# A change to a kernel

A Trainium2 kernel in Tile for eight cores. Each change is traced through the code before it is run; then its result is given, and at the end why.

## The inputs

From the reference program:

~~~python
kernel_name = 'mk_adj_preln_d2_adj_r2_8a7747'
~~~

The reference program's inputs, by name, type and shape, before any split over the cores:

~~~text
x: bfloat16 [1354, 128]
adj: bfloat16 [1354, 1354]
L0_gnn_weight: bfloat16 [128, 128]
L0_gnn_bias: bfloat16 [128]
L1_gnn_Wq: bfloat16 [1024, 128]
L1_gnn_Wk: bfloat16 [1024, 128]
L1_gnn_Wv: bfloat16 [1024, 128]
L1_gnn_Wo: bfloat16 [128, 1024]
~~~

## The kernel

This version passes the check below.

~~~python
import math
import concourse.bass as bass
from concourse import mybir, bass_isa
from concourse.masks import make_identity
BF = mybir.dt.bfloat16
F32 = mybir.dt.float32
AF = mybir.ActivationFunctionType
OP = mybir.AluOpType
AX = mybir.AxisListType
ET = mybir.EngineType
N = 1354
D = 128
H = 8
NT = 11
TAIL = N - 128 * (NT - 1)
HPC = 16
GPC = HPC * N
R = 170
GP = R * 128
QC = 452
AC = 339
ATMAX = 0.5 * math.log(1.996 / 0.004)
SCALE = D ** -0.5
QKMAX = 20.0
QKLIM = (QKMAX / SCALE) ** 2
SUMLO, SUMHI = math.exp(-5.0), math.exp(30.0)
def input_shard_spec():
    return {}
def tsz(t):
    return 128 if t < NT - 1 else TAIL
def kernel(tc, ins, outs):
    nc = tc.nc
    x, adj = ins["x"], ins["adj"]
    W, bias = ins["L0_gnn_weight"], ins["L0_gnn_bias"]
    Wo = ins["L1_gnn_Wo"]
    out = outs[0]
    V_, S_, P_, T_ = nc.vector, nc.scalar, nc.gpsimd, nc.tensor
    pid = nc.sync.partition_id()
    r0 = nc.sync.snap(pid * 169 + (pid // 4), min_val=0, max_val=1184)
    off = nc.sync.snap((pid % 4) * 32, min_val=0, max_val=96)
    off_p = (nc.gpsimd.partition_id() % 4) * 32
    LH = HPC - 1
    LP = (LH * N) % 128
    lp = nc.vector.snap((nc.vector.partition_id() % 4) * 32 + LP, min_val=LP, max_val=LP + 96)
    off_a = (nc.scalar.partition_id() % 4) * 32
    import contextlib
    with contextlib.ExitStack() as es:
        cs = es.enter_context(tc.sbuf_pool(name="cs", bufs=1))
        ps = es.enter_context(tc.psum_pool(name="ps", bufs=2))
        dr = es.enter_context(tc.tile_pool(name="dr", bufs=1, space=bass.MemoryType.DRAM))
        es2 = contextlib.ExitStack()
        pr = es2.enter_context(tc.sbuf_pool(name="pr", bufs=1))
        def pS(dtype=F32):
            if dtype is F32:
                return ps.tile([128, 3, 512], F32, name="S", tag="S")
            return ps.tile([128, 3072], BF, name="Sb", tag="S")
        def pA(dtype=F32):
            if dtype is F32:
                return ps.tile([128, 512], F32, name="A", tag="A")
            return ps.tile([128, 1024], BF, name="Ab", tag="A")
        es.enter_context(tc.manual_schedule(engines={ET.PE, ET.Activation, ET.DVE, ET.Pool, ET.SP}))
        xo = cs.tile([128, 2, D], BF, name="xo")
        V_.memset(xo[:], 0.0)
        Ws = cs.tile([128, D], BF, name="Ws")
        nc.scalar.dma_start(out=Ws[:], in_=W[:, :])
        brow = cs.tile([128, D], BF, name="brow")
        nc.scalar.dma_start(out=brow[:], in_=bias[:].partition_broadcast(128))
        wraw = {}
        def load_w(nm, eng):
            w = pr.tile([128, H, D], BF, name="w" + nm)
            pat = "(h j) d -> j h d" if nm == "v" else "(j h) d -> j h d"
            eng.dma_start(out=w[:], in_=ins["L1_gnn_W" + nm][:, :].rearrange(pat, h=H))
            wraw[nm] = w
        load_w("k", nc.scalar)
        load_w("q", nc.scalar)
        S_.preload_act_table_set("natural_log_exp_and_others")
        nc.sync.dma_start(out=xo[:, 0, :], in_=x[bass.ds(r0, 128), :])
        nc.sync.dma_start(out=xo[0:42, 1, :], in_=x[bass.ds(r0 + 128, 42), :])
        ao = pr.tile([128, 2, N], BF, name="ao")
        nc.sync.dma_start(out=ao[:, 0, :], in_=adj[bass.ds(r0, 128), :])
        nc.sync.dma_start(out=ao[0:42, 1, :], in_=adj[bass.ds(r0 + 128, 42), :])
        ad = pr.tile([128, NT, N], BF, name="ad")
        for c0 in range(0, N, 384):
            c1 = min(c0 + 384, N)
            nc.sync.dma_start(out=ad[:, 0:10, c0:c1], in_=adj[0:1280, c0:c1].rearrange("(t p) m -> p t m", p=128))
            nc.sync.dma_start(out=ad[0:TAIL, 10, c0:c1], in_=adj[1280:N, c0:c1])
        ident = cs.tile([128, 128], BF, name="ident")
        make_identity(nc, ident[:])
        hp = cs.tile([128, 4], F32, name="hp")
        P_.memset(hp[:], 0.5)
        xt = cs.tile([128, 2, D + 2], BF, name="xt")
        P_.memset(xt[:], 0.0)
        sup = cs.tile([128, 2, D], F32, name="sup")
        P_.memset(sup[:], 0.0)
        lnb = cs.tile([128, 1], F32, name="lnb")
        P_.memset(lnb[:], -20.0 * math.log(2.0))
        eps = cs.tile([128, 1], F32, name="eps")
        P_.memset(eps[:], 1e-5)
        wo = cs.tile([128, 128, H], BF, name="wo")
        qT = cs.tile([128, HPC, QC], BF, name="qT")
        kT = cs.tile([128, HPC, N], BF, name="kT")
        E = cs.tile([128, NT, 3 * QC], BF, name="E")
        mcol = cs.tile([128, 1], F32, name="mcol")
        bnd = cs.tile([128, 8], F32, name="bnd")
        Vt = cs.tile([128, HPC, NT, 32], BF, name="Vt")
        P_.memset(E[:, :, N:], 1.0)
        P_.memset(qT[:, :, 450:452], 0.0)
        dq0 = {nm: dr.tile([H, 24 * 128], BF, name="d0" + nm) for nm in "qk"}
        dv0 = dr.tile([24 * 128, H], BF, name="dv0")
        dq = {nm: dr.tile([H, GP], BF, name="d" + nm) for nm in "qk"}
        dvn = dr.tile([GP, H], BF, name="dvn")
        dO = dr.tile([18, GP + 96], BF, name="dO")
        drow = dr.tile([8, D], BF, name="drow")
        mrow = cs.tile([1, 4], F32, name="mrow")
        P_.memset(mrow[:], 0.0)
        P_.memset(mrow[:, 0:1], 1.0)
        P_.memset(mcol[:], 1.0)
        fill = cs.tile([18, 128], BF, name="fill")
        P_.memset(fill[:], 0.0)
        P_.memset(bnd[:], 0.0)
        dm = dr.tile([4, 1], F32, name="dm")
        nc.sync.dma_start(out=dm[:, :].rearrange("a b -> b a"), in_=mrow[:])
        nc.sync.dma_start(out=mcol[0:1, :], in_=dm[bass.ds(pid % 4, 1), :])
        nc.sync.dma_start(out=dO[:, 0:96], in_=fill[:, 0:96])
        nc.sync.dma_start(out=dO[:, 96 + GPC:GP + 96], in_=fill[:, 0:GP - GPC])
        nc.sync.dma_start(out=dO[0:9, 96 + LH * N:96 + LH * N + 1408].rearrange("e (k f) -> e k f", f=128),
                          in_=fill[0:9, :].unsqueeze(1).to_broadcast([9, 11, 128]))
        for c in (3, 7):
            nc.sync.dma_start(out=drow[c:c + 1, :], in_=fill[0:1, :])
        def late_setup():
            P_.memset(Vt[:], 0.0)
            P_.memset(Vt[:, :, :, 8:9], 1.0)
        _c = [0]
        def col(n=2, dt=F32):
            _c[0] += 1
            return cs.tile([128, n], dt, name=f"c{_c[0]}")
        def div(o, a, b):
            q = col(a.shape[1])
            V_.reciprocal(q[:], b[:])
            V_.tensor_mul(o[:], a[:], q[:])
        blocks = ((0, 128), (128, R))
        junk = cs.tile([128, D], F32, name="junk")
        junk2 = cs.tile([128, D], F32, name="junk2")
        bn2, bnv, bt, b0, b1, bth, bf_, y2, y21, zc = [col(1) for _ in range(10)]
        V_.scalar_tensor_tensor(junk2[:], brow[:], 1.0, brow[:], OP.mult, OP.mult, accum_out=bn2[:])
        P_.tensor_tensor(bnv[:], bn2[:], hp[:, 0:1], OP.pow)
        P_.tensor_scalar_max(bnv[:], bnv[:], 1e-15)
        st = cs.tile([128, 2, 6], F32, name="st")
        mv = cs.tile([128, 2, 2], F32, name="mv")
        g = cs.tile([128, 2, D], BF, name="g")
        for b in range(2):
            V_.bn_stats(st[:, b, :], xo[:, b, :])
        for b in range(2):
            V_.bn_aggr(mv[:, b, :], st[:, b, :])
        for b in range(2):
            V_.tensor_scalar(g[:, b, :], xo[:, b, :], mv[:, b, 0:1], 0.0, OP.subtract, OP.max)
        ve, rve, sg, xn2, r, xn = [col() for _ in range(6)]
        V_.tensor_scalar_add(ve[:], mv[:, :, 1], 1e-5)
        V_.reciprocal(rve[:], ve[:])
        pW = pA(BF)
        T_.transpose(pW[:, 0:128], Ws[:], ident[:])
        WT = cs.tile([128, D], BF, name="WT")
        S_.activation(WT[:], pW[:, 0:128], AF.Copy)
        S_.activation(bt[:], bnv[:], AF.Exp, scale=-2.0)
        pg = pA(BF)
        for b in range(2):
            T_.transpose(pg[:, b * 128:b * 128 + 128], g[:, b, :], ident[:])
        gT = cs.tile([128, 256], BF, name="gT")
        V_.tensor_copy(gT[:], pg[:, 0:256])
        for b in range(2):
            S_.activation(junk[:], g[:, b, :], AF.Square, accum_out=sg[:, b:b + 1])
        Gp = pA()
        for b in range(2):
            T_.matmul(Gp[:, 160 * b:160 * b + 128], lhsT=gT[:, b * 128:b * 128 + 128], rhs=WT[:], start=True, stop=True)
        P_.tensor_tensor(r[:], rve[:], hp[:, 0:2], OP.pow)
        V_.tensor_mul(xn2[:], sg[:], rve[:])
        V_.tensor_scalar(b0[:], bt[:], -1.0, 1.0, OP.mult, OP.add)
        V_.tensor_scalar_add(b1[:], bt[:], 1.0)
        V_.tensor_scalar_max(xn2[:], xn2[:], 1e-30)
        P_.tensor_tensor(xn[:], xn2[:], hp[:, 0:2], OP.pow)
        gq = col()
        for b in range(2):
            S_.activation(junk[:], Gp[:, 160 * b:160 * b + 128], AF.Square, accum_out=gq[:, b:b + 1])
        div(bth, b0, b1)
        V_.tensor_scalar_min(bth[:], bth[:], 0.996)
        mxn2, mxn, imx, dh2, k0 = [col() for _ in range(5)]
        V_.tensor_mul(mxn2[:], gq[:], rve[:])
        V_.tensor_scalar_max(mxn2[:], mxn2[:], 1e-30)
        P_.tensor_tensor(mxn[:], mxn2[:], hp[:, 0:2], OP.pow)
        load_w("v", nc.gpsimd)
        div(bf_, bth, bnv)
        V_.tensor_mul(y2[:], bth[:], bth[:])
        hbr = cs.tile([128, D], F32, name="hbr")
        V_.tensor_scalar_mul(hbr[:], brow[:], bf_[:])
        V_.tensor_scalar_add(y21[:], y2[:], 1.0)
        aoT = pr.tile([128, 16, R], BF, name="aoT")
        ao_p = []
        def ao_flip(b):
            p = pS(BF)
            pv = p[:].rearrange("p (t c) -> p t c", c=256)
            kk = (128, 42)[b]
            for c in range(8):
                m0 = 169 * c + c // 4 + 128 * b
                T_.transpose(pv[0:kk, c, 0:128], ao[:, 0, m0:m0 + kk], ident[:])
                T_.transpose(pv[0:kk, c, 128:R], ao[0:42, 1, m0:m0 + kk], ident[0:42, 0:42])
            ao_p.append(pv)
        ao_flip(0)
        def artanh2(src, cap):
            nd, ln, o = col(4), col(4), col()
            V_.tensor_scalar(nd[:, 0:2], src, cap, 1.0, OP.min, OP.add)
            V_.tensor_scalar(nd[:, 2:4], src, cap, 1.0, OP.min, OP.subtract)
            V_.tensor_scalar_mul(nd[:, 2:4], nd[:, 2:4], -1.0)
            S_.activation(ln[:], nd[:], AF.Ln)
            V_.tensor_sub(o[:], ln[:, 0:2], ln[:, 2:4])
            return o
        at1 = artanh2(xn[:], 0.99999988)
        div(k0, at1, xn)
        s2, tt, t1, t0, al, k1 = [col() for _ in range(6)]
        V_.tensor_mul(s2[:], mxn[:], k0[:])
        S_.activation(tt[:], s2[:], AF.Exp, scale=-1.0)
        zb = cs.tile([128, 1], BF, name="zb")
        V_.scalar_tensor_tensor(junk2[:], WT[:], 1.0, hbr[:], OP.mult, OP.mult, accum_out=zc[:])
        V_.reciprocal(imx[:], mxn[:])
        V_.tensor_copy(zb[:], zc[:])
        for b in range(2):
            T_.matmul(Gp[:, 160 * b + 128:160 * b + 129], lhsT=gT[:, b * 128:b * 128 + 128], rhs=zb[:], start=True, stop=True,
                      skip_group_check=True)
        ao_flip(1)
        V_.tensor_scalar(t0[:], tt[:], -1.0, 1.0, OP.mult, OP.add)
        V_.tensor_scalar_add(t1[:], tt[:], 1.0)
        div(al, t0, t1)
        V_.tensor_scalar_min(al[:], al[:], 0.996)
        dsrc = Gp[:, 0:320].rearrange("p (b c) -> p b c", c=160)[:, :, 128]
        V_.scalar_tensor_tensor(dh2[:], dsrc, 2.0, r[:], OP.mult, OP.mult)
        V_.tensor_mul(k1[:], imx[:], dh2[:])
        xy2, x2, Ap, Q, q_, P1, u_, w_, den, rd, rd2, am = [col() for _ in range(12)]
        V_.tensor_mul(xy2[:], al[:], k1[:])
        V_.tensor_mul(x2[:], al[:], al[:])
        V_.tensor_mul(am[:], al[:], imx[:])
        V_.tensor_scalar_add(Ap[:], xy2[:], y21[:])
        V_.tensor_scalar(Q[:], x2[:], -1.0, 1.0, OP.mult, OP.add)
        V_.scalar_tensor_tensor(q_[:], x2[:], y2[:], xy2[:], OP.mult, OP.add)
        V_.tensor_mul(P1[:], Ap[:], al[:])
        V_.tensor_mul(u_[:], Ap[:], xy2[:])
        V_.tensor_scalar(den[:], q_[:], 1.0, 1e-15, OP.add, OP.max)
        V_.tensor_mul(P1[:], P1[:], P1[:])
        V_.scalar_tensor_tensor(w_[:], Q[:], y2[:], u_[:], OP.mult, OP.add)
        V_.reciprocal(rd[:], den[:])
        V_.tensor_mul(w_[:], w_[:], Q[:])
        V_.tensor_mul(rd2[:], rd[:], rd[:])
        h2, hn, ac, bc, ihn, ra = [col() for _ in range(6)]
        V_.tensor_add(h2[:], P1[:], w_[:])
        V_.tensor_mul(h2[:], h2[:], rd2[:])
        V_.tensor_scalar_max(h2[:], h2[:], 1e-30)
        def warm(n):
            p = pA()
            for _ in range(n):
                T_.matmul(p[:, 0:512], lhsT=ident[:], rhs=ao[:, 0, 0:512], start=True, stop=True)
        def e_step(t):
            m = tsz(t)
            p = pS(BF)
            for n in range(NT):
                k = tsz(n)
                T_.transpose(p[0:m, n * 128:n * 128 + k], ad[0:k, n, t * 128:t * 128 + m], ident[0:k, 0:k])
            S_.activation(E[0:m, t, 0:N], p[0:m, 0:N], AF.Exp, scale=2.0)
        S_.activation(aoT[:, 0:8, :], ao_p[0][:, 0:8, 0:R], AF.Copy)
        S_.activation(hn[:], h2[:], AF.Ln, scale=float(2.0 ** 40))
        S_.activation(hn[:], hn[:], AF.Exp, scale=0.5, bias=lnb[:])
        V_.tensor_mul(ac[:], Ap[:], am[:])
        V_.tensor_mul(rd2[:], r[:], rd[:])
        V_.tensor_mul(ac[:], ac[:], rd2[:])
        V_.tensor_mul(bc[:], Q[:], rd[:])
        V_.tensor_scalar_mul(ac[:], ac[:], 0.5)
        V_.tensor_scalar_mul(bc[:], bc[:], 0.5)
        at2_ = artanh2(hn[:], 0.996)
        e_step(0)
        V_.reciprocal(ihn[:], hn[:])
        V_.tensor_mul(ra[:], at2_[:], ihn[:])
        V_.tensor_mul(ac[:], ac[:], ra[:])
        V_.tensor_mul(xt[:, :, D], bc[:], ra[:])
        for b, (c0, c1) in enumerate(blocks):
            V_.tensor_scalar_mul(xt[0:c1 - c0, b, 0:D], Gp[0:c1 - c0, 160 * b:160 * b + 128], ac[0:c1 - c0, b:b + 1])
        xe = cs.tile([128, 8, 2 * (D + 2)], BF, name="xe")
        with tc.collective(replica_groups=[list(range(8))], shared_outs=[xe[:]], sems=1) as cc:
            (recv,) = cc.sems
            cc.remote_dma_broadcast_einops(xe[:], xt[:].rearrange("p b f -> p (b f)"), remote_sem=recv,
                                           repeat="R p f -> S p R f")
            nc.gpsimd.dma_start(out=wo[:], in_=Wo[:, :].rearrange("o (j h) -> o j h", h=H))
            cc.wait_inc(recv, 16, acquire=[xe[:]])
        wT = {}
        def flip(nm):
            w = pr.tile([128, H * 128], BF, name="wT" + nm)
            p = pA(BF)
            for h in range(H):
                T_.transpose(p[:, h * 128:h * 128 + 128], wraw[nm][:, h, :], ident[:])
            V_.tensor_copy(w[:], p[:])
            wT[nm] = w
        V_.tensor_copy(aoT[0:42, 8:16, :], ao_p[1][0:42, 0:8, 0:R])
        e_step(1)
        e_step(2)
        flip("k")
        flip("q")
        warm(4)
        sp = pA()
        xv = xe[:].rearrange("p c (b f) -> p c b f", b=2)
        for b, (c0, c1) in enumerate(blocks):
            i_ = 0
            for bb in range(2):
                for c in range(8):
                    kk = 128 if bb == 0 else (42 if c in (3, 7) else 41)
                    T_.matmul(sp[0:c1 - c0, 160 * b:160 * b + D + 1], lhsT=aoT[0:kk, 8 * bb + c, c0:c1],
                              rhs=xv[0:kk, c, bb, 0:D + 1], start=(i_ == 0), stop=(i_ == 15))
                    i_ += 1
        spc = col()
        for b, n_ in ((0, 128), (1, 42)):
            V_.tensor_copy(spc[0:n_, b:b + 1], sp[0:n_, 160 * b + D:160 * b + D + 1])
        for b, n_ in ((0, 128), (1, 42)):
            V_.scalar_tensor_tensor(sup[0:n_, b, :], hbr[0:n_, :], spc[0:n_, b:b + 1], sp[0:n_, 160 * b:160 * b + D],
                                    OP.mult, OP.add)
        s4, n4 = col(4), col(4)
        for b in range(2):
            S_.activation(junk[:], sup[:, b, :], AF.Square, accum_out=s4[:, b:b + 1])
        rsu = cs.tile([128, 2, D], F32, name="rsu")
        for b in range(2):
            V_.scalar_tensor_tensor(junk2[:], sup[:, b, :], 0.0, sup[:, b, :], OP.max, OP.mult, accum_out=s4[:, 2 + b:3 + b])
        V_.tensor_scalar_max(rsu[:], sup[:], 0.0)
        V_.tensor_scalar_max(s4[:], s4[:], 1e-30)
        P_.tensor_tensor(n4[:], s4[:], hp[:], OP.pow)
        late_setup()
        flip("v")
        e_step(3)
        warm(2)
        e_step(4)
        warm(2)
        f2, n2, c2, tq, u0, u1, i4 = [col() for _ in range(7)]
        V_.reciprocal(i4[:], n4[:, 0:2])
        V_.scalar_tensor_tensor(f2[:], n4[:, 0:2], ATMAX, i4[:], OP.min, OP.mult)
        V_.tensor_mul(n2[:], f2[:], n4[:, 2:4])
        V_.tensor_scalar_max(n2[:], n2[:], 1e-15)
        S_.activation(tq[:], n2[:], AF.Exp, scale=-2.0)
        e_step(5)
        warm(2)
        e_step(6)
        warm(2)
        V_.reciprocal(c2[:], n2[:])
        V_.tensor_mul(c2[:], c2[:], f2[:])
        V_.tensor_scalar(u0[:], tq[:], -1.0, 1.0, OP.mult, OP.add)
        V_.tensor_scalar_add(u1[:], tq[:], 1.0)
        div(u0, u0, u1)
        V_.scalar_tensor_tensor(c2[:], u0[:], 0.996, c2[:], OP.min, OP.mult)
        x1 = cs.tile([128, 2, D], F32, name="x1")
        for b in range(2):
            V_.scalar_tensor_tensor(x1[:, b, :], rsu[:, b, :], c2[:, b:b + 1], xo[:, b, :], OP.mult, OP.add)
        x1m = cs.tile([128, 2, D], F32, name="x1m")
        st2 = cs.tile([128, 2, 6], F32, name="st2")
        mv2 = cs.tile([128, 2, 2], F32, name="mv2")
        h1 = cs.tile([128, 2, D], BF, name="h1")
        rst = col(2)
        for b in range(2):
            V_.bn_stats(st2[:, b, :], x1[:, b, :])
        for b in range(2):
            V_.bn_aggr(mv2[:, b, :], st2[:, b, :])
        S_.activation(rst[:], mv2[:, :, 1], AF.Ln, bias=eps[:])
        S_.activation(rst[:], rst[:], AF.Exp, scale=-0.5)
        e_step(7)
        for b in range(2):
            V_.tensor_scalar(h1[:, b, :], x1[:, b, :], mv2[:, b, 0:1], rst[:, b:b + 1], OP.subtract, OP.mult)
        h1T = cs.tile([128, R], BF, name="h1T")
        warm(2)
        p = pA(BF)
        T_.transpose(p[:, 0:128], h1[:, 0, :], ident[:])
        T_.transpose(p[:, 128:R], h1[0:42, 1, :], ident[0:42, 0:42])
        V_.tensor_scalar_max(h1T[:], p[:, 0:R], 0.0)
        gsq = []
        def qkv(nm, b, split):
            c0, c1 = blocks[b]
            n_ = c1 - c0
            sb = pr.tile([128, H, 128], BF, name="qkvsb", bufs=6)
            dst = sb[0:n_, :, :].rearrange("p a b -> p (a b)")
            if split:
                pp = pS()
                ph = [pp[0:n_, 0, :], pp[0:n_, 1, :]]
            else:
                ph = [pA()[0:n_, :], pA()[0:n_, :]]
            for hf in range(2):
                T_.matmul(ph[hf], lhsT=h1T[:, c0:c1], rhs=wT[nm][:, hf * 512:hf * 512 + 512], start=True, stop=True)
            for hf in range(2):
                if split and hf == 0:
                    S_.activation(dst[:, 0:512], ph[0], AF.Copy)
                else:
                    V_.tensor_copy(dst[:, hf * 512:hf * 512 + 512], ph[hf])
            return nm, b, sb, n_, dst
        def put0(nm, sb, eng):
            if nm == "v":
                eng.dma_start(out=dv0[:, :].rearrange("(r j) h -> r (j h)", j=128), in_=sb[0:24].rearrange("r h j -> r (h j)"))
            else:
                eng.dma_start(out=dq0[nm][:, :].rearrange("h (r j) -> r h j", j=128), in_=sb[0:24])
        def put(nm, b, sb, n_, dst):
            c0, c1 = blocks[b]
            if nm == "v":
                nc.sync.dma_start(out=dvn[c0 * 128:c1 * 128, :].rearrange("(r j) h -> r (j h)", j=128), in_=dst)
                return
            nc.sync.dma_start(out=dq[nm][:, :].rearrange("h (r j) -> r h j", j=128)[c0:c1], in_=sb[0:n_])
            sqt = cs.tile([128, H, 128], BF, name="sqt", bufs=4)
            P_.tensor_mul(sqt[0:n_], sb[0:n_], sb[0:n_])
            gsq.append((n_, sqt))
        def load_heads(nm, d0, d1, eng):
            src = dq0 if d1 <= 2 else dq
            n_ = d1 - d0
            o_ = off if eng is nc.sync else off_a
            hv = src[nm][:, bass.ds(o_ + d0 * N, n_ * N)].rearrange("h (D n) -> h D n", n=N)
            for gi in range(3):
                if nm == "k":
                    eng.dma_start(out=kT[32 * gi:32 * gi + H, d0:d1, :], in_=hv)
                else:
                    w_ = QC if gi < 2 else 450
                    eng.dma_start(out=qT[32 * gi:32 * gi + H, d0:d1, 0:w_], in_=hv[:, :, gi * QC:gi * QC + w_])
        def load_v(hd, eng=nc.sync, o_=off):
            for t0_, n_ in ((0, 1280), (1280, TAIL)):
                src = (dv0 if hd < 2 else dvn)[bass.ds(o_ + (hd * N + t0_), n_), :]
                if t0_ == 0:
                    eng.dma_start(out=Vt[:, hd, 0:10, 0:H], in_=src.rearrange("(t m) h -> m t h", m=128))
                else:
                    eng.dma_start(out=Vt[0:TAIL, hd, 10, 0:H], in_=src)
        ka = qkv("k", 0, True)
        put0("k", ka[2], nc.sync)
        qa = qkv("q", 0, True)
        put0("q", qa[2], nc.scalar)
        va = qkv("v", 0, False)
        e_step(8)
        put0("v", va[2], nc.scalar)
        load_heads("k", 0, 2, nc.sync)
        load_heads("q", 0, 2, nc.sync)
        kb_ = qkv("k", 1, False)
        e_step(9)
        qb_ = qkv("q", 1, False)
        e_step(10)
        vb_ = qkv("v", 1, False)
        load_v(0)
        load_v(1)
        for it in (ka, kb_, qa, qb_, va, vb_):
            put(*it)
        load_heads("k", 2, 16, nc.sync)
        load_heads("q", 2, 16, nc.sync)
        P_.tensor_scalar_mul(x1m[:, 0, :], x1[:, 0, :], mcol[:])
        woT = cs.tile([128, H, D], BF, name="woT")
        def flip_wo(h0):
            p = pA(BF)
            for h in range(h0, h0 + 4):
                T_.transpose(p[:, (h - h0) * 128:(h - h0) * 128 + 128], wo[:, :, h], ident[:])
            V_.tensor_copy(woT[:, h0:h0 + 4, :].rearrange("p a b -> p (a b)"), p[:, 0:512])
        rsel = cs.tile([128, 1], F32, name="rsel")
        P_.memset(rsel[:], 0.0)
        for c in range(4):
            P_.affine_select(out=rsel[:], in_=rsel[:], pattern=[[0, 1]], compare_op=OP.not_equal, fill=1.0,
                             base=-(32 * c + 8), channel_multiplier=1)
        flag = cs.tile([1, 1], mybir.dt.int32, name="flag")
        def bound_qk(i):
            n_, sqt = gsq[i]
            p = pA()
            for h in range(H):
                T_.matmul(p[0:n_, 0:128], lhsT=ident[0:n_, 0:n_], rhs=sqt[0:n_, h, :], start=(h == 0), stop=(h == H - 1))
                if h == 3:
                    yield
            V_.reduce_max(bnd[0:n_, i:i + 1], p[0:n_, 0:128], axis=AX.X)
        def bound_sum(ot):
            V_.reduce_max(bnd[:, 4:5], ot[:], axis=AX.X)
            V_.tensor_reduce(bnd[:, 5:6], ot[:], axis=AX.X, op=OP.min)
            V_.tensor_scalar(bnd[:, 4:5], bnd[:, 4:5], SUMHI, rsel[:], OP.is_gt, OP.mult)
            V_.tensor_scalar(bnd[:, 5:6], bnd[:, 5:6], SUMLO, rsel[:], OP.is_lt, OP.mult)
        def bound_flag():
            bal = cs.tile([128, 8], F32, name="bal")
            P_.partition_all_reduce(bal[:], bnd[:], channels=128, reduce_op=bass_isa.ReduceOp.max)
            yield
            b3 = cs.tile([1, 4], F32, name="b3")
            V_.tensor_tensor(b3[:, 0:1], bal[0:1, 0:1], bal[0:1, 2:3], OP.max)
            V_.tensor_tensor(b3[:, 1:2], bal[0:1, 1:2], bal[0:1, 3:4], OP.max)
            V_.tensor_mul(b3[:, 0:1], b3[:, 0:1], b3[:, 1:2])
            V_.tensor_single_scalar(b3[:, 0:1], b3[:, 0:1], QKLIM, OP.is_ge)
            V_.tensor_tensor(b3[:, 1:2], bal[0:1, 4:5], bal[0:1, 5:6], OP.max)
            V_.tensor_tensor(flag[:], b3[:, 0:1], b3[:, 1:2], OP.max)
            yield
        es2.close()
        wk = es.enter_context(tc.sbuf_pool(name="wk", bufs=3, reuse_waits="tile"))
        fl = {}
        dvh = dr.tile([H, N], BF, name="dvh")
        def slow_path():
            for hd in range(HPC):
                hb = hd * N
                nc.sync.dma_start(out=dvh[:, :].rearrange("h m -> m h"), in_=dvn[bass.ds(off + hb, N), :],
                                  allow_slow_non_contiguous=True)
                kh = [wk.tile([128, N], BF, name=f"fk{h}", bufs=1) for h in range(H)]
                share = ["oi0", "oi1", "oT0", "oT1", "ev0", "ev1", "fv6", "fv7"]
                vh = [wk.tile([128, N], BF, name=f"fv{h}", tag=share[h], bufs=1) for h in range(H)]
                for h in range(H):
                    nc.sync.dma_start(out=kh[h][:], in_=dq["k"][h, bass.ds(off + hb, N)].partition_broadcast(128))
                    nc.sync.dma_start(out=vh[h][:], in_=dvh[h, :].partition_broadcast(128))
                for n in range(NT):
                    k = tsz(n)
                    qb = wk.tile([128, H], BF, name="fqb", bufs=1)
                    nc.sync.dma_start(out=qb[0:k], in_=dq["q"][:, bass.ds(off + hb + n * 128, k)].rearrange("h n -> n h"),
                                      allow_slow_non_contiguous=True)
                    qf = wk.tile([128, H], F32, name="fqf", bufs=1)
                    V_.tensor_copy(qf[0:k], qb[0:k])
                    ar = wk.tile([128, N], BF, name="far", tag="pe", bufs=3)
                    nc.sync.dma_start(out=ar[0:k], in_=adj[n * 128:n * 128 + k, :])
                    sc = wk.tile([128, N], F32, name="fsc", bufs=1)
                    V_.tensor_scalar_mul(sc[0:k], ar[0:k], 2.0 / SCALE)
                    for h in range(H):
                        V_.scalar_tensor_tensor(sc[0:k], kh[h][0:k], qf[0:k, h:h + 1], sc[0:k], OP.mult, OP.add)
                    mx = wk.tile([128, 1], F32, name="fmx", bufs=1)
                    V_.reduce_max(mx[0:k], sc[0:k], axis=AX.X)
                    V_.tensor_scalar_mul(mx[0:k], mx[0:k], -SCALE)
                    pb = wk.tile([128, N], BF, name="fpb", tag="pe", bufs=3)
                    S_.activation(pb[0:k], sc[0:k], AF.Exp, scale=SCALE, bias=mx[0:k])
                    of = wk.tile([128, 9], F32, name="fof", bufs=1)
                    for h in range(H):
                        V_.scalar_tensor_tensor(sc[0:k], pb[0:k], 1.0, vh[h][0:k], OP.mult, OP.mult,
                                                accum_out=of[0:k, h:h + 1])
                    V_.reduce_sum(of[0:k, 8:9], pb[0:k], axis=AX.X)
                    ob = wk.tile([128, 9], BF, name="fob", bufs=1)
                    V_.tensor_copy(ob[0:k], of[0:k])
                    nc.sync.dma_start(out=dO[9:18, hb + 96 + n * 128:hb + 96 + n * 128 + k].rearrange("e n -> n e"), in_=ob[0:k],
                                      allow_slow_non_contiguous=True)
        def guard():
            f = nc.values_load(flag[:], engines=[ET.DVE, ET.Activation, ET.SP], min_val=0, max_val=1)
            with tc.If(f > 0, preferred_fallthrough_block=False):
                slow_path()
        every = {}
        nb = wk.tile([64, D], BF, name="nb", bufs=1)
        P_.memset(nb[:], 0.0)
        x1n = wk.tile([64, D], F32, name="x1n", bufs=1)
        yc = wk.tile([12, D], F32, name="yc", bufs=1)
        ot2 = wk.tile([128, 2, 384], BF, name="ot2", bufs=1)
        P_.memset(ot2[:, 1, :], 0.0)
        halves = [out[1 + 677 * hf:677 + 677 * hf, :].rearrange("(c r) d -> r c d", r=169) for hf in range(2)]
        def spread(nm, src, n_):
            ev = wk.tile([n_, 8, D], BF, name=nm, bufs=1)
            with tc.collective(replica_groups=[list(range(8))], shared_outs=[ev[:]], sems=1) as cc:
                (recv,) = cc.sems
                cc.remote_dma_broadcast_einops(ev[:], src, remote_sem=recv, repeat="R p f -> S p R f")
                cc.wait_inc(recv, 16, acquire=[ev[:]])
            return ev
        def project(b):
            n_ = 128 if b == 0 else 42
            fs = nc.sync.value_load(flag[:], min_val=0, max_val=1)
            dv = dO[bass.ds(fs * 9, 9), bass.ds(96 - off, GP)].rearrange("e (r j) -> r e j", j=128)
            oi = wk.tile([128, 9, 128], BF, name=f"oi{b}", bufs=1)
            if b == 0:
                nc.sync.dma_start(out=oi[:], in_=dv[0:128])
            else:
                nc.sync.dma_start(out=oi[0:42], in_=dv[128:170])
            yield
            p = pA(BF)
            T_.transpose(p[:, 0:n_], oi[0:n_, 8, :], ident[0:n_, 0:n_])
            rc = wk.tile([128, 128], F32, name=f"rc{b}", bufs=1)
            V_.tensor_scalar_max(rc[:, 0:n_], p[:, 0:n_], 1e-36)
            V_.reciprocal(rc[:, 0:n_], rc[:, 0:n_])
            yield
            oT = wk.tile([128, H, 128], BF, name=f"oT{b}", bufs=1)
            for h0 in (0, 4):
                p = pA(BF)
                for h in range(h0, h0 + 4):
                    T_.transpose(p[:, (h - h0) * 128:(h - h0) * 128 + n_], oi[0:n_, h, :], ident[0:n_, 0:n_])
                V_.tensor_mul(oT[:, h0:h0 + 4, 0:n_], p[:, 0:512].rearrange("p (h r) -> p h r", h=4)[:, :, 0:n_],
                              rc[:, 0:n_].unsqueeze(1).to_broadcast([128, 4, n_]))
                yield
            p = pA()
            for h in range(H):
                T_.matmul(p[0:n_, 0:D], lhsT=oT[:, h, 0:n_], rhs=woT[:, h, :], start=(h == 0), stop=(h == H - 1))
                if h == 3:
                    yield
            ys = wk.tile([128, D], BF, name=f"ys{b}", bufs=1)
            if b == 0:
                V_.tensor_add(ys[0:n_], p[0:n_, 0:D], x1m[:, 0, :])
                ev = spread("ev0", ys[:], 128)
                for hf in range(2):
                    nc.sync.dma_start(out=halves[hf][0:127], in_=ev[1:128, 4 * hf:4 * hf + 4, :])
                    nc.sync.dma_start(out=out[677 * hf:677 * hf + 1, :].unsqueeze(1), in_=ev[0:1, 4 * hf:4 * hf + 1, :])
                    nc.sync.dma_start(out=drow[4 * hf:4 * hf + 3, :].unsqueeze(0), in_=ev[0:1, 4 * hf + 1:4 * hf + 4, :])
                nc.sync.dma_start(out=nb[41:42, :], in_=drow[bass.ds(pid, 1), :])
            else:
                V_.tensor_add(x1n[0:42], x1[0:42, 1, :], nb[0:42])
                yf = wk.tile([42, D], F32, name="yf", bufs=1)
                V_.tensor_add(yf[:], p[0:42, 0:D], x1n[0:42])
                V_.tensor_copy(ys[0:30], yf[0:30])
                nc.sync.dma_start(out=yc[:], in_=yf[30:42, :])
                ev = spread("ev1", ys[0:30], 30)
                for hf in range(2):
                    nc.sync.dma_start(out=halves[hf][127:157], in_=ev[:, 4 * hf:4 * hf + 4, :])
            yield
        def finish_last(a):
            V_.tensor_copy(ot2[:, 0, :], a[:, 0:384])
            p = pA(BF)
            for c in range(3):
                T_.transpose(p[:, c * 128:c * 128 + 128], ot2[:].rearrange("p a b -> p (a b)")[:, bass.ds(fst * 384 + c * 128, 128)],
                             ident[:])
            rc = wk.tile([128, 12], F32, name="rcl", bufs=1)
            pv = p[:, 0:384].rearrange("p (q c e) -> p q c e", q=3, c=4)
            rv = rc[:].rearrange("p (c q) -> p q c", c=4)
            V_.tensor_scalar_max(rv, pv[:, :, :, 8], 1e-36)
            V_.reciprocal(rc[:], rc[:])
            oT = wk.tile([128, H, 12], BF, name="oTl", bufs=1)
            for q in range(3):
                V_.tensor_mul(oT[:].rearrange("p h (c q) -> p q h c", c=4)[:, q], pv[:, q, :, 0:H].rearrange("p c h -> p h c"),
                              rv[:, q].unsqueeze(1).to_broadcast([128, H, 4]))
            p = pA()
            for h in range(H):
                T_.matmul(p[0:12, 0:D], lhsT=oT[:, h, :], rhs=woT[:, h, :], start=(h == 0), stop=(h == H - 1))
            ys = wk.tile([12, D], BF, name="ysl", bufs=1)
            V_.tensor_add(ys[:], p[0:12, 0:D], yc[:])
            ev = spread("ev2", ys[:], 12)
            for hf, eng in ((0, nc.sync), (1, nc.scalar)):
                eng.dma_start(out=halves[hf][157:169], in_=ev[:, 4 * hf:4 * hf + 4, :])
        units = [(hd, t) for hd in range(HPC) for t in range(NT)]
        ptile, acc = {}, {}
        def av(i):
            hd, t = units[i]
            m = tsz(t)
            if t == 0:
                acc[hd] = pA()
            a = acc[hd]
            pt = ptile.pop(i)
            w_ = AC if hd < LH else 384
            for c in range(4):
                cols = slice(AC * c, AC * c + AC) if hd < LH else slice(384 * c, 384 * c + 384)
                T_.matmul(a[32 * c:32 * c + 32, 0:w_], lhsT=Vt[0:m, hd, t, :], rhs=pt[0:m, cols],
                          start=(t == 0), stop=(t == NT - 1), skip_group_check=True, tile_position=(0, 32 * c))
            if t == NT - 1 and hd == LH:
                finish_last(a)
            elif t == NT - 1:
                ot = wk.tile([128, AC], BF, name="ot", bufs=3)
                V_.tensor_copy(ot[:], a[:, 0:AC])
                if hd == 0:
                    bound_sum(ot)
                for c in range(4):
                    ln = AC if c < 3 else N - 3 * AC
                    i0 = 96 + N * hd + AC * c
                    nc.sync.dma_start(out=dO[0:9, i0:i0 + ln], in_=ot[32 * c:32 * c + 9, 0:ln])
                acc.pop(hd)
        if True:
            LAG = 3
            g0 = project(0)
            bf = bound_flag()
            todo = {}
            for k_ in range(4):
                gq_ = bound_qk(k_)
                todo[2 + k_, 5] = todo[2 + k_, 7] = lambda gq_=gq_: next(gq_, 0)
            todo[6, 6] = todo[7, 6] = lambda: next(bf)
            todo[8, 6] = guard
            todo[9, 5] = lambda: flip_wo(0)
            todo[9, 7] = lambda: flip_wo(4)
            for key in ((13, 3), (13, 10), (14, 5), (14, 6), (14, 7), (14, 8)):
                todo[key] = lambda: next(g0)
            g1 = project(1)
            for t in (3, 6, 7, 8, 9, 10):
                todo[15, t] = lambda: next(g1)
            for i, (hd, t) in enumerate(units):
                if (hd, t) == (12, 6):
                    fst = nc.tensor.value_load(flag[:], min_val=0, max_val=1)
                m = tsz(t)
                s = pS()
                for gi in range(3):
                    T_.matmul(s[0:m, gi, 0:QC], lhsT=kT[32 * gi:32 * gi + H, hd, t * 128:t * 128 + m],
                              rhs=qT[32 * gi:32 * gi + H, hd, :], start=True, stop=True, tile_position=(32 * gi, 0))
                pe = wk.tile([128, 3 * QC], BF, name="pe", bufs=3)
                S_.activation(pe[0:m].rearrange("p (a b) -> p a b", b=QC), s[0:m, :, 0:QC], AF.Exp, scale=SCALE)
                pt = wk.tile([128, 12 * 128], BF, name="pt", bufs=5)
                if hd < LH:
                    V_.tensor_mul(pt[0:m, 0:3 * QC], pe[0:m], E[0:m, t, :])
                else:
                    P_.memset(pt[0:m], 0.0)
                    V_.tensor_mul(pt[0:m, bass.ds(lp, N)], pe[0:m, 0:N], E[0:m, t, 0:N])
                ptile[i] = pt
                if t == 0 and hd + 2 < HPC:
                    load_v(hd + 2)
                if (hd, t) in todo:
                    todo[hd, t]()
                if i >= LAG:
                    av(i - LAG)
            for i in range(len(units) - LAG, len(units)):
                av(i)
~~~

## The check

Each version is built for the chip and then run in the instruction-level simulator with its race detector on. The run must end, and the outputs must be finite and agree with the reference within bounds. A version can fail by a data race, a semaphore race, a deadlock, NaN or inf, wrong values, a read of memory that it has not written, or a refusal by the build. The simulator fills memory that was never written with NaN and refuses most reads of bytes that still belong to an earlier tile. Tile gives a tile its slot at its first write; tiles of one tag take their slots in the order in which the code first writes them, while other ready work may be reordered; a deadlock over slots is found when the kernel is built.

## Change 1, to the kernel above

~~~diff
--- before.py
+++ after.py
@@ -38,7 +38,7 @@
     pid = nc.sync.partition_id()
     r0 = nc.sync.snap(pid * 169 + (pid // 4), min_val=0, max_val=1184)
     off = nc.sync.snap((pid % 4) * 32, min_val=0, max_val=96)
-    off_p = (nc.gpsimd.partition_id() % 4) * 32
+    pid_p = nc.gpsimd.partition_id()
     LH = HPC - 1
     LP = (LH * N) % 128
     lp = nc.vector.snap((nc.vector.partition_id() % 4) * 32 + LP, min_val=LP, max_val=LP + 96)
@@ -556,6 +556,8 @@
             rc = wk.tile([128, 128], F32, name=f"rc{b}", bufs=1)
             V_.tensor_scalar_max(rc[:, 0:n_], p[:, 0:n_], 1e-36)
             V_.reciprocal(rc[:, 0:n_], rc[:, 0:n_])
+            if b == 1:
+                V_.tensor_add(x1n[0:42], x1[0:42, 1, :], nb[0:42])
             yield
             oT = wk.tile([128, H, 128], BF, name=f"oT{b}", bufs=1)
             for h0 in (0, 4):
@@ -575,12 +577,13 @@
                 V_.tensor_add(ys[0:n_], p[0:n_, 0:D], x1m[:, 0, :])
                 ev = spread("ev0", ys[:], 128)
                 for hf in range(2):
+                    nc.gpsimd.dma_start(out=drow[4 * hf:4 * hf + 3, :].unsqueeze(0), in_=ev[0:1, 4 * hf + 1:4 * hf + 4, :])
+                nc.gpsimd.dma_start(out=nb[41:42, :], in_=drow[bass.ds(pid_p, 1), :])
+                yield
+                for hf in range(2):
                     nc.sync.dma_start(out=halves[hf][0:127], in_=ev[1:128, 4 * hf:4 * hf + 4, :])
                     nc.sync.dma_start(out=out[677 * hf:677 * hf + 1, :].unsqueeze(1), in_=ev[0:1, 4 * hf:4 * hf + 1, :])
-                    nc.sync.dma_start(out=drow[4 * hf:4 * hf + 3, :].unsqueeze(0), in_=ev[0:1, 4 * hf + 1:4 * hf + 4, :])
-                nc.sync.dma_start(out=nb[41:42, :], in_=drow[bass.ds(pid, 1), :])
             else:
-                V_.tensor_add(x1n[0:42], x1[0:42, 1, :], nb[0:42])
                 yf = wk.tile([42, D], F32, name="yf", bufs=1)
                 V_.tensor_add(yf[:], p[0:42, 0:D], x1n[0:42])
                 V_.tensor_copy(ys[0:30], yf[0:30])
@@ -650,10 +653,10 @@
             todo[8, 6] = guard
             todo[9, 5] = lambda: flip_wo(0)
             todo[9, 7] = lambda: flip_wo(4)
-            for key in ((13, 3), (13, 10), (14, 5), (14, 6), (14, 7), (14, 8)):
+            for key in ((13, 3), (13, 10), (14, 5), (14, 7), (14, 9), (14, 10), (15, 4)):
                 todo[key] = lambda: next(g0)
             g1 = project(1)
-            for t in (3, 6, 7, 8, 9, 10):
+            for t in (3, 10):
                 todo[15, t] = lambda: next(g1)
             for i, (hd, t) in enumerate(units):
                 if (hd, t) == (12, 6):
@@ -669,7 +672,8 @@
                 if hd < LH:
                     V_.tensor_mul(pt[0:m, 0:3 * QC], pe[0:m], E[0:m, t, :])
                 else:
-                    P_.memset(pt[0:m], 0.0)
+                    P_.memset(pt[0:m, 0:LP + 96], 0.0)
+                    P_.memset(pt[0:m, LP + N:], 0.0)
                     V_.tensor_mul(pt[0:m, bass.ds(lp, N)], pe[0:m, 0:N], E[0:m, t, 0:N])
                 ptile[i] = pt
                 if t == 0 and hd + 2 < HPC:
@@ -679,4 +683,7 @@
                 if i >= LAG:
                     av(i - LAG)
             for i in range(len(units) - LAG, len(units)):
+                next(g1)
+                if i == len(units) - 1:
+                    next(g1)
                 av(i)
~~~

### Trace

**1. Hunks.**
- `off_p` becomes `pid_p = nc.gpsimd.partition_id()`, a Pool value.
- The `x1n` add moves from the last segment of `project(1)` to its second. It touches `x1n`, `x1`, `nb`.
- In `project(0)`, the `drow` stores and the `nb` load move from the SP queue to the Pool queue, a `yield` follows, and the `halves`/`out` stores come after it.
- `g0` gets seven keys, and `g1` gets (15,3) and (15,10).
- The last-head `pt` memset becomes two: `[0, LP+96)` and `[LP+N, 1536)`.
- The tail loop calls `next(g1)` before each `av`, and twice before the last.

**2. `off_p` / `pid_p`.** Does any line still read `off_p`? `load_v` defaults to `o_=off`, `load_heads` uses `off` or `off_a`, and `project` uses `off`. Nothing printed names `off_p`. `pid_p` is read only in `drow[bass.ds(pid_p, 1), :]`, on a Pool DMA, so the value belongs to the engine that uses it. `drow` has 8 rows and there are eight cores, so the index is 0 to 7. The guard's `If` runs on DVE, Activation and SP, and rewrites no printed Pool register.

**3. Generator counts.** `project(0)` now yields after the `oi` DMA, after `rc`, after `h0=0`, after `h0=4`, at `h == 3`, after the `nb` load, and at the end: seven. Its keys are (13,3), (13,10), (14,5), (14,7), (14,9), (14,10), (15,4): seven. `project(1)` yields six times. It is advanced at (15,3) and (15,10), then at tail indices 173, 174, 175, then once more at 175: six. No call reaches `StopIteration`, and no segment is left out. No key collides with another entry of `todo`.

**4. Data read by `g1`'s first segment.** The `oi1` load at (15,3) reads `dv[128:170]`. Head 14's last `av` runs in trip (15,2), since LAG is 3, and issues its `dO` stores there. The load is issued a trip later, and Tile's dependency on `dO` makes it wait for those stores. Head 15's columns hold the early zero fill. `g0`'s first segment still sits at (13,3), after head 12's stores in (13,2); its 128 rows end at column 16384 + 96 - off, before head 12's end at 96 + 17602.

**5. PSUM tag A, two slots.** Could `g0`'s output tile `p`, held across a yield, leave none? It is opened at (14,9) and read at (14,10). In that span `acc[14]` is the only other live A tile. `acc[15]` is first written in trip (15,3), after `acc[14]` is drained in (15,2). In (15,10), `g1` takes one short tile beside `acc[15]`. In the tail, index 173 gives the transposes for h 0 to 3, 174 those for 4 to 7, and 175 both halves of the output matmul back to back. All are read by DVE before `av(175)` calls `finish_last`, which copies `a` first and then takes its own tiles. At most two are live throughout.

**6. The Pool DMAs.** Are the stores and the load ordered? The `drow` stores read `ev` after `cc.wait_inc(recv, 16, acquire=[ev[:]])`. The `nb` load reads a `drow` row just stored, or row 3 or 7 stored early from SP. The Trainium skill's DMA page says that one queue does not order two DMAs, so a completion wait is needed; Tile tracks `drow` as a DRAM tile and a runtime row index can meet every store, so the wait is generated. Data is bfloat16 on both sides, so no cast arises, and a plain copy is allowed from Pool. The row mapping, `drow[p]` from `ev` column p+1, is unaltered.

`nb` itself: `P_.memset(nb[:], 0.0)` writes all 64 rows, the DMA writes row 41, and DVE reads rows 0 to 41 in (15,10). The write is emitted in (14,10), earlier than the read. `x1n` is written there and read in segment six, still in DVE order.

**7. Can the Pool queue lock?** Pool now waits for `ev0` and then for `drow` before the memsets of (15,0). Those memsets gate `pt`, hence the DVE multiply and the PE `av` of head 15. `ev0` needs every core's `ys0`, which depends on work emitted by (14,10), none of it on head 15 memsets. DVE's wait for `nb` in (15,10) points only to earlier work too. No cycle closes; the cost is a stall.

**8. The delayed output stores.** Does `ev` survive until (15,4)? It is a local of the generator, and tag `ev0` has one slot whose other user is the slow path at (8,6). No later tile takes it. The stores cover `halves[0:127]` and rows 0 and 677, the same disjoint regions.

**9. The two memsets.** LH·N = 20310, and 20310 − 158·128 = 86 = LP. `lp` is 86, 118, 150 or 182. The first memset covers 0 to 181, the second 1440 to 1535. For lp = 86 the multiply fills 86 to 1439, meeting the second memset exactly. For lp = 118 it fills 118 to 1471. For lp = 182 it fills 182 to 1535. Every column of 1536 is written in each case.

Order is the harder question: for lp = 118 and above, the multiply overlaps the second memset, which must come first or zeros would erase data. `lp` is snapped with `min_val=LP, max_val=LP + 96`, so the multiply's reach is 86 to 1535 and overlaps both memsets; Tile derives a write-after-write wait from that. How the tracker bounds a runtime slice is not printed; only a reading at the minimum offset would miss it.

The multiply also writes 182 to 1439, which no memset now covers. Could it reach an old tile's bytes? It waits for a Pool memset that waits for the slot's release, so the slot is free by then. Rows `0:m` suffice, since `av` reads `pt[0:m, cols]`.

**10. `finish_last`.** It adds `yc`, loaded by SP from `yf[30:42]` in `g1`'s last segment. That segment runs in the second `next(g1)` at index 175, ahead of `av(175)`, so the writer precedes the reader and Tile adds the DMA wait. The collectives stay in the order `ev0`, `ev1`, `ev2` on every core.

**11. Weighing.** No fault was found. The riskiest new access is the memset `pt[0:m, LP + N:]` against the multiply at `lp`; the `min_val`/`max_val` bounds on `lp` close it. Next is the Pool load of `nb` after the `drow` stores, closed by the tile dependency on `drow`. The forecast is a pass, with a small remainder for a race in the runtime slice.

Verdict before the run: it passes the check (chance of passing: 86 in 100).

### Result

The version passed the check.

## Why change 1 passed

A near version read memory that it had not written, or went out of bounds:

~~~text
concourse.bass_interp.WorkerFailure: Worker process crashed during simulation: 1 (exit code 1), 2 (exit code 1), 3 (exit code 1), 4 (exit code 1), 5 (exit code 1), 6 (exit code 1), 7 (exit code 1), 8 (exit code 1)
Worker 1 raised RuntimeError: Attempt to read data for sbuf tensor yc_783 (id: 133) accessed memory that's potentially conflicting with
- wk_121 (line 70, id: 9)
(The other workers' errors are in this exception's `raised`, and on stderr.)
~~~

From that version to this one:

~~~diff
--- before.py
+++ after.py
@@ -557,4 +557,6 @@
             V_.tensor_scalar_max(rc[:, 0:n_], p[:, 0:n_], 1e-36)
             V_.reciprocal(rc[:, 0:n_], rc[:, 0:n_])
+            if b == 1:
+                V_.tensor_add(x1n[0:42], x1[0:42, 1, :], nb[0:42])
             yield
             oT = wk.tile([128, H, 128], BF, name=f"oT{b}", bufs=1)
@@ -583,5 +585,4 @@
                     nc.sync.dma_start(out=out[677 * hf:677 * hf + 1, :].unsqueeze(1), in_=ev[0:1, 4 * hf:4 * hf + 1, :])
             else:
-                V_.tensor_add(x1n[0:42], x1[0:42, 1, :], nb[0:42])
                 yf = wk.tile([42, D], F32, name="yf", bufs=1)
                 V_.tensor_add(yf[:], p[0:42, 0:D], x1n[0:42])
@@ -684,4 +685,5 @@
             for i in range(len(units) - LAG, len(units)):
                 next(g1)
+                if i == len(units) - 1:
+                    next(g1)
                 av(i)
-            next(g1)
~~~

The easiest place to break is the order of `yc`. Its only writer, `nc.sync.dma_start(out=yc[:], in_=yf[30:42, :])`, sits in the sixth segment of `project(1)`. Its only reader, `V_.tensor_add(ys[:], p[0:12, 0:D], yc[:])`, runs in `finish_last`, called by `av(175)`.

`g1` is advanced at (15,3) and (15,10), then once each before `av(173)`, `av(174)` and `av(175)`: five segments. The line `if i == len(units) - 1: next(g1)` issues the sixth before `av(175)`. The write is then traced first, and Tile adds the DMA wait.

The near version made that sixth call after the loop. The reader was traced before any write had given `yc` its slot, so no dependency could protect it. The message fits: the read of `yc_783` met memory "potentially conflicting with" `wk_121`, the tile `load_w` names `"w" + nm` at line 70, from pool `pr`, which `es2.close()` closed before pool `wk` was opened. The deciding rule, that the simulator refuses most reads of bytes that still belong to an earlier tile, comes from the check's text. The moved `x1n` add does not bear on this fault.

The trace in hindsight. The forecast was right. Step 10 decided it: it sets the second `next(g1)` at index 175 "ahead of `av(175)`", so `yc` is written before it is read. Step 3's counts hold: seven segments for `g0`, and 2 + 3 + 1 = 6 for `g1`.

Step 11 ranks the memset at `pt[0:m, LP + N:]` as riskiest; the near run shows that the `yc` order was the place that broke.

Step 9 left open how the tracker bounds the runtime slice at `lp`. The pass does not show how it does so, but no race was reported on the overlap of memset and multiply. It also bears out steps 6 and 7 there, with no race on `drow` or `nb` and no lock of Pool. Chip behaviour is not run.

To carry over. When a change moves the steps of a Python generator that emits instructions, count its yields against its `next` calls and check that the segment writing a tile is emitted before the line that reads it, down to the last trip of the tail loop.
